# A change to a kernel

A Trainium2 kernel in raw Bass. Each change is traced through the code before it is run; then its result is given, and at the end why.

## The inputs

From the reference program:

~~~python
kernel_name = 'mk_adaln_d2_jaxref_r8_abd6d9'
~~~

The reference program's inputs, by name, type and shape:

~~~text
L0_attn_x: float32 [1, 1024, 256]
L0_attn_Wq: float32 [2048, 256]
L0_attn_Wk: float32 [512, 256]
L0_attn_Wv: float32 [512, 256]
L0_attn_Wo: float32 [256, 2048]
L0_attn_q_scale: float32 [128]
L0_attn_k_scale: float32 [128]
L0_ffn_w_gate: float32 [256, 64]
L0_ffn_w_shared_up: float32 [256, 128]
L0_ffn_w_shared_down: float32 [64, 256]
L0_ffn_w_up: float32 [64, 256, 64]
L0_ffn_w_down: float32 [64, 32, 256]
L0_c: float32 [1, 256]
L0_wmod: float32 [256, 1536]
L1_attn_log_A_diag: float32 [128]
L1_attn_B_mat: float32 [128, 256]
L1_attn_C_mat: float32 [256, 128]
L1_attn_D_vec: float32 [256]
L1_attn_ln_w: float32 [256]
L1_attn_ln_b: float32 [256]
L1_ffn_gate_weight: float32 [8, 256]
L1_ffn_gate_up_proj: float32 [8, 1024, 256]
L1_ffn_down_proj: float32 [8, 256, 512]
L1_c: float32 [1, 256]
L1_wmod: float32 [256, 1536]
~~~

## The kernel

This version passes the check below. Parts that the changes do not touch are left out, as marked.

~~~python
import concourse.bass as bass
from concourse import mybir
from contextlib import ExitStack
F32 = mybir.dt.float32
F32R = mybir.dt.float32r
BF16 = mybir.dt.bfloat16
I32 = mybir.dt.int32
U32 = mybir.dt.uint32
ALU = mybir.AluOpType
ACT = mybir.ActivationFunctionType
AX = mybir.AxisListType
P = 128
T, D = 1024, 256
NT = T // P
# ... lines 15 to 18 left out
E1, H1, TOPK1 = 8, 512, 2
EPT0 = P // H0
IT0 = E0 // EPT0
NSTATE = 128
QKV = HPG * HD + 2 * HD
PAIRS = TOPK1 * NT
SLOTS1 = P
NBE = 8
# ... lines 27 to 32 stand in the diff
NB1 = NBE + NBL
NXG = 6
NYO = 3
UNUSED = 4096
MASKED = -1e30
EPS_Q = 1e-6
EPS_LN = 1e-5
RSQRT_SEED = float(0x5F3759DF)
# ... lines 41 to 102 left out
def norm_part_at(n):
    for half in range(PHASES):
        s = n - (FIRST if half == 0 else PHASE * (half - 1))
        part = s - (5 if half % 2 or half == 0 else 8)
# ... lines 107 to 109 left out
def bank_plan():
    order, at, groups, needed, first_unit, whole_head = [], {}, 0, {}, {}, {}
    for n in range(FIRST, LAST):
        row = at.setdefault(n, [])
        def take(kind, index, detail=None):
            row.append((kind, index, detail, len(order)))
            order.append((kind, index))
        for k, u, j0, nb in prob_blocks_at(n):
            take("p", groups, (k, u, j0, nb))
# ... lines 119 to 124 left out
        for kind, index in projection_at(n):
# ... lines 126 to 147 left out
        if (m // HPG) % 2:
            free += [NP * m + 1, NP * m + 3]
        else:
            free.append(NP * m + 3)
    return base, free
# ... lines 153 to 159 stand in the diff
    def keep(name, shape, dt=F32):
        return ctx.enter_context(nc.sbuf_tensor(name, shape, dt))
    with ctx:
        x = keep("x", [P, NT, D])
        ident = keep("ident", [P, P])
# ... lines 165 to 169 left out
        iota128 = keep("iota128", [P, NB1])
        row_id = keep("row_id", [P, 1])
# ... lines 172 to 174 left out
        gates = keep("gates", [P, 4, D])
# ... lines 176 to 186 left out
        def stage(*specs):
            with ExitStack() as s:
                return [s.enter_context(nc.sbuf_tensor(name, shape, dt)) for name, shape, dt in specs]
        (hT_hi, hT_lo) = stage(("hT_hi", [P, KC, T], F32R), ("hT_lo", [P, KC, T], F32R))
        (xg, xgT, hidT, yo) = stage(
            ("xg", [P, NXG, D], F32), ("xgT", [P, 2, KC, SLOTS1], F32), ("hidT", [P, 2, H1 // P, SLOTS1], F32),
            ("yo", [P, NYO, D], F32))
        keep("under_hT", [P, 2 * KC * T])
        first_layer = ExitStack()
        def weights(name, shape, dt=F32):
            return first_layer.enter_context(nc.sbuf_tensor(name, shape, dt))
        wqkv_hi = weights("wqkv_hi", [P, KC, QKV], F32R)
        (wqkv_raw,) = stage(("wqkv_raw", [P, KC, QKV], F32))
# ... lines 200 to 213 left out
        (wo_raw,) = stage(("wo_raw", [P, HPG, D], F32))
        (wo_lo,) = stage(("wo_lo", [P, HPG, D], F32R))
        weights("under_wo", [P, HPG, D])
        (v_hi, v_lo, prob, pT_hi, pT_lo, oT_hi, oT_lo, r_sb, o_f, mx, negb, rsum, rinv, rqs, gabs) = stage(
            ("v_hi", [P, 16, HD], F32R), ("v_lo", [P, 16, HD], F32R),
            ("prob", [P, 3, T], F32),
# ... lines 220 to 224 left out
        _, wmod, _, hT_a, _, xn_a, wmod1_t = stage(
            ("beside_v", [P, 16 * 256], F32), ("wmod", [P, KC, 6 * D], F32), ("beside_pT", [P, 16 * 256], F32),
            ("hT_a", [P, KC, T], F32), ("beside_pT_lo", [P, 16 * 256], F32), ("xn_a", [P, NT, D], F32),
            ("wmod1_t", [P, KC, 6 * D], F32))
        first_layer.close()
        HT = NT // 2
        xn_h = keep("xn_h", [P, HT, D])
        hT_h = keep("hT_h", [P, KC, 512])
        key = keep("key", [P, HT, E0])
        sig = keep("sig", [P, HT, E0])
        sel = keep("sel", [P, HT, E0])
        eq = keep("eq", [P, HT, E0])
        ws = keep("ws", [P, HT, E0])
        wc = keep("wc", [P, HT, E0])
# ... lines 239 to 244 left out
        wT = keep("wT", [E0, 512])
        w_sp, wbc, fa, _, _, _, fc, hid_hi, hid_lo = stage(
            ("w_sp", [P, NW, 2, 6 * P], F32R), ("wbc", [P, NC0, 512], F32), ("fa", [P, 2, 512], F32),
            ("beside_expert", [P, 2 * 256], F32), ("last_expert", [P, 8 * 256], F32), ("beside_fa", [P, 2, 512], F32),
            ("fc", [P, 2, 512], F32), ("hid_hi", [P, 2, 512], F32R), ("hid_lo", [P, 2, 512], F32R))
# ... lines 250 to 256 stand in the diff
            ("fill_top", [P, 8], F32), ("taken", [P, E1], F32),
            ("ends", [P, 4, E1], F32), ("count_i", [P, 2, E1], I32), ("pos_i", [P, 2, PAIRS], I32),
            ("in_block", [P, PAIRS], F32), ("block_at", [P, PAIRS], F32), ("block_end", [P, NBL, E1], F32),
            ("owner", [P, NBL], F32), ("code", [P, NBL], F32), ("token_f", [P, NBL], I32), ("empty", [P, NBL], F32),
# ... lines 261 to 268 stand in the diff
        wgate1 = keep("wgate1", [P, KC, E1])
        bT = keep("bT", [P, KC, NSTATE])
        cT = keep("cT", [P, D])
        hs = keep("hs", [P, T])
        zT = keep("zT", [P, KC, 512])
# ... lines 274 to 283 left out
        ps = ctx.enter_context(nc.psum_tensor("ps", [P, 8, 512], F32))
        (setup_loaded, x_loaded, consts_ready, c_tanh, c_ready, mod_done, mod_ready, vec_step, ln_normed,
# ... lines 286 to 289 left out
         wo_scaled, y_added, kv_projected, key_sums, keys_copied, q_sums, r_spread, r_copied, o_normed) = [sem(n) for n in (
# ... lines 291 to 295 left out
            "wo_scaled y_added kv_projected key_sums keys_copied q_sums r_spread r_copied o_normed").split()]
        (gate_loaded, logits_done, logits_exp, shifted, sel_ready, counted, wc_ready,
         wc_transposed, wT_ready, wT_stored, w_ready, up_done, silu_done, gated, weighted,
         hid_hi_done, hid_lo_done, down_done, ssm_loaded, a_step, u_done, scanned, hc_done, z_ready,
         z_transposed, stored) = [sem(n) for n in (
            "gate_loaded logits_done logits_exp shifted sel_ready counted wc_ready "
            "wc_transposed wT_ready wT_stored w_ready up_done silu_done gated weighted "
            "hid_hi_done hid_lo_done down_done ssm_loaded a_step u_done scanned hc_done z_ready "
            "z_transposed stored").split()]
        w_raw_in = [sem(f"w_raw_in{b}") for b in range(NW)]
        wbc_in = [sem(f"wbc_in{b}") for b in range(NC0)]
# ... lines 307 to 319 stand in the diff
        rest_mod_loaded = sem("rest_mod_loaded")
        mod1_loaded = sem("mod1_loaded")
        mod_copied = sem("mod_copied")
        banks_marked = sem("banks_marked")
        x_in_sum = sem("x_in_sum")
        gate_up_done = sem("gate_up_done")
        places_ready = sem("places_ready")
        first_rows_stored = sem("first_rows_stored")
        c_loaded = sem("c_loaded")
        scales_loaded = sem("scales_loaded")
        x_rest_loaded = sem("x_rest_loaded")
        gates0_ready = sem("gates0_ready")
        cols_done = sem("cols_done")
        cols_copied = sem("cols_copied")
        sums_read = sem("sums_read")
        shift_ready = sem("shift_ready")
        rows_normed = sem("rows_normed")
        key_copied = sem("key_copied")
# ... lines 338 to 344 stand in the diff
            return range(4 * h, 4 * h + 4)
        block = ctx.enter_context(nc.Block())
        @block.sync
        def _(sp):
            sp.dma_start(ccol[:], c_d).then_inc(c_loaded, 16)
            sp.dma_start(wmod[:, :, 0:2 * D], wmod_d[:, 0, :, 0:2 * D]).then_inc(first_mod_loaded, 16)
            sp.dma_start(const[:], const_d).then_inc(setup_loaded, 16)
            sp.dma_start(wqkv_raw[:], w_attn_d[0]).then_inc(wqkv_raw_in, 16)
            sp.dma_start(qks[:], qk_scale_d).then_inc(scales_loaded, 16)
            sp.dma_start(wmod[:, :, 2 * D:], wmod_d[:, 0, :, 2 * D:]).then_inc(rest_mod_loaded, 16)
            sp.dma_start(wo_raw[:], w_out_d[0]).then_inc(wo_raw_in, 16)
            sp.dma_start(wmod1_t[:], wmod_d[:, 1, :, :]).then_inc(mod1_loaded, 16)
            for g in range(NG):
                if g < NG - 1:
                    sp.wait_ge(projected, g * NT + NT)
                    sp.dma_start(wqkv_raw[:], w_attn_d[g + 1]).then_inc(wqkv_raw_in, 16)
                if g > 0:
                    sp.wait_ge(wo_done, g * 4)
                    sp.dma_start(wo_raw[:], w_out_d[g]).then_inc(wo_raw_in, 16)
            def load_weights(u):
                if u >= NW:
                    sp.wait_ge(down_done, u - NW + 1)
                sp.dma_start(w_raw[:, u % NW, 1, :], ffn0_d[u % (1 + IT0)]).then_inc(w_raw_in[u % NW], 16)
            def load_gate_up(e):
                sp.dma_start(wgu[:, e, :], gate_up_d[:, e, :]).then_inc(w1_loaded, 16)
            rows0 = wt0_d.rearrange("(i e) t -> i e t", e=EPT0)
            combine_loads = [0]
            def load_combine(u):
# ... lines 373 to 375 left out
                if k >= NC0:
                    sp.wait_ge(weighted, weighted_by(k - NC0))
                sp.wait_ge(wT_stored, 16 * h + 16)
                sp.dma_start(wbc[:, k % NC0, :], rows0[i - 1][:, 512 * h:512 * h + 512].unsqueeze(1).to_broadcast(
                    [EPT0, H0, 512])).then_inc(wbc_in[k % NC0], 16)
            sp.wait_ge(scored, STEPS - PHASE)
            sp.wait_ge(square_sums, PHASES * 4)
            sp.wait_ge(key_sums, PHASES * 4)
            sp.dma_start(wgate[:], gate0_d).then_inc(gate_loaded, 16)
            for u in range(3):
                load_weights(u)
            sp.wait_ge(scored, STEPS)
            for u in range(3, 4):
                load_weights(u)
            sp.wait_ge(y_added, 4 * NG)
# ... lines 391 to 394 left out
            sp.dma_start(svec[:], ssm_vec_d).then_inc(ssm_loaded, 16)
            sp.dma_start(bT[:], bmat_d).then_inc(ssm_loaded, 16)
            sp.dma_start(cT[:], cmat_d).then_inc(ssm_loaded, 16)
            sp.dma_start(lnwb[:], lnwb_d.unsqueeze(0).to_broadcast([P, 2, D])).then_inc(ssm_loaded, 16)
            sp.dma_start(wgate1[:], gate1_d).then_inc(ssm_loaded, 16)
            for u in range(4, UNITS):
# ... lines 401 to 404 left out
                if 6 <= u < 6 + 3 * E1 and u % 3 == 0:
                    e = (u - 6) // 3
                    sp.dma_start(wdn[:, e, :, :], down1_d[:, e, :, :]).then_inc(w1_loaded, 16)
                if u == 28:
                    load_gate_up(7)
            for e in range(3):
                sp.wait_ge(down_done, UNITS - 4 + e)
                load_gate_up(e)
            sp.wait_ge(weighted, UNITS)
            load_gate_up(5)
            load_gate_up(6)
# ... lines 416 to 433 stand in the diff
            pool.wait_ge(one_ready, 1)
            def split(raw, hi, lo, raw_in, value, high, high_value, ready):
                pool.wait_ge(raw_in, value)
                nc.gpsimd.tensor_tensor(hi, raw, one[:].to_broadcast(list(raw.shape)) if len(raw.shape) == 2 else
                                        one[:].unsqueeze(2).to_broadcast(list(raw.shape)),
                                        ALU.mult).then_inc(high, 1)
                pool.wait_ge(high, high_value)
                nc.gpsimd.tensor_tensor(lo, raw, hi, ALU.subtract).then_inc(ready, 1)
            def outputs_low(m):
                pool.wait_ge(oT_hi_done, m + 1)
                nc.gpsimd.tensor_tensor(oT_lo[:, m % HPG, :], o_f[:], oT_hi[:, m % HPG, :],
                                        ALU.subtract).then_inc(oT_lo_done, 1)
            def normalise_keys(half):
                pool.wait_ge(keys_copied, 4 * half + 4)
                pool.wait_ge(qk_norm_step, half * NORM_STEPS + NORM_STEPS - 1)
                nc.gpsimd.tensor_tensor(k_f[:], k_f[:], rs_y[:, 16:20].unsqueeze(2).to_broadcast([P, 4, HD]),
                                        ALU.mult).then_inc(k_normed, 1)
            def output_weights(g):
                pool.wait_ge(gates0_ready, 1)
                pool.wait_ge(wo_raw_in, 16 * g + 16)
                nc.gpsimd.tensor_tensor(wo_raw[:], wo_raw[:], gates[:, 0:1, :].to_broadcast([P, HPG, D]),
                                        ALU.mult).then_inc(wo_scaled, 1)
                pool.wait_ge(wo_scaled, g + 1)
                split(wo_raw[:], wo_hi[:], wo_lo[:], wo_raw_in, 16 * g + 16, wo_high, g + 1, wo_ready)
            def scale_down(u):
                b = u % NW
                pool.wait_ge(w_raw_in[b], 16 * (u // NW) + 16)
                nc.gpsimd.tensor_tensor(w_raw[:, b, 1, 4 * P:], w_raw[:, b, 1, 4 * P:], gates[:, 1, :],
                                        ALU.mult).then_inc(w_scaled, 1)
            def weights_low(u):
                b = u % NW
                pool.wait_ge(w_high, u + 1)
                nc.gpsimd.tensor_tensor(w_sp[:, b, 1, :], w_raw[:, b, 1, :], w_sp[:, b, 0, :],
                                        ALU.subtract).then_inc(w_ready, 1)
            def shifted_rows(h):
                pool.wait_ge(gates1_ready, 2)
                pool.wait_ge(x_kept, 2 * h + 2)
                nc.gpsimd.tensor_tensor(x_b[:, 4 * h:4 * h + 4, :], x[:, 4 * h:4 * h + 4, :],
                                        lnwb[:, 1:2, :].to_broadcast([P, HT, D]), ALU.add).then_inc(x_shifted, 1)
            pool.wait_ge(wqkv_high, 1)
            for cols in (slice(HPG * HD, QKV), slice(0, HPG * HD)):
                nc.gpsimd.tensor_tensor(wqkv_lo[:, :, cols], wqkv_raw[:, :, cols], wqkv_hi[:, :, cols],
                                        ALU.subtract).then_inc(wqkv_ready, 1)
            normalise_keys(0)
            for g in range(NG):
# ... lines 479 to 483 left out
                if g < NG - 1:
                    split(wqkv_raw[:], wqkv_hi[:], wqkv_lo[:], wqkv_raw_in, 16 * g + 32, wqkv_high, g + 2, wqkv_ready)
# ... lines 486 to 508 left out
            def gather(b):
                if b >= NXG:
                    pool.wait_ge(xg_transposed, b - NXG + 1)
                nc.gpsimd.indirect_dma_start(
                    out=xg[:, b % NXG, :], out_offset=None, in_=first_rows1_d if b < NBE else rows1_d,
                    in_offset=bass.IndirectOffsetOnAxis(ap=token_i[:, b:b + 1], axis=0)
                ).then_inc(xg_in[b % NXG], 16)
            def scatter(b):
# ... lines 517 to 525 stand in the diff
            for b in range(NXG):
                if b == 3:
                    pool.wait_ge(ln_normed, NT + 2)
                    shifted_rows(1)
                gather(b)
            for b in range(NB1):
                scatter(b)
                if b == FIRST_LATE:
                    pool.wait_ge(slots_ready, 2)
                    pool.wait_ge(rows_stored, 32)
                    for c in range(NBE, b + NXG):
                        gather(c)
                if b + NXG < (NBE if b < FIRST_LATE else NB1):
                    gather(b + NXG)
        @block.scalar
        def _(act):
# ... lines 542 to 551 left out
            nc.scalar.activation(iota128[:], const[:, 3 * P:3 * P + NB1], ACT.Copy, scale=float(SLOTS1))
            nc.scalar.activation(row_id[:], const[:, 4 * P:4 * P + 1], ACT.Copy)
            nc.scalar.activation(iota[:], const[:, 3 * P:4 * P], ACT.Copy).then_inc(consts_ready, 1)
            def modulate_input(hf, kc):
                act.wait_ge(mod_ready, 1)
                b = 2 * hf + kc
                act.wait_ge(ln_transposed, b + 1)
                cols = hT_a[:, kc, hf * 512:hf * 512 + 512]
                nc.scalar.activation(cols, ps[:, INPUT_BANKS[hf][kc], :], ACT.Identity, bias=modc[:, 0, kc:kc + 1],
                                     scale=opc[:, 0, 2 + kc:3 + kc]).then_inc(h_full, 1)
                act.wait_ge(h_full, b + 1)
                nc.scalar.activation(hT_hi[:, kc, hf * 512:hf * 512 + 512], cols, ACT.Copy).then_inc(h_hi, 1)
# ... lines 564 to 571 left out
            rows1 = rows1_d.rearrange("(t p) d -> p t d", p=P)
            def store_rows(h, act_count):
# ... lines 574 to 579 left out
                act.dma_start(rows1[:, 4 * h:4 * h + 4, :], xn_r[:, 4 * h:4 * h + 4, :]).then_inc(rows_stored, 16)
# ... lines 581 to 589 left out
            def combine_out(h, bank):
# ... lines 591 to 595 left out
                act.dma_start(wt0_d[:, 512 * h:512 * h + 512], wT[:]).then_inc(wT_stored, 16)
# ... lines 597 to 615 left out
            def probs_high(index, detail, place):
                k, u, j0, nb = detail
# ... lines 618 to 784 left out
            for b in range(NB1 + 1):
                if b < NB1:
# ... lines 787 to 789 left out
                    nc.scalar.activation(fa1[:, b % 2, :], ps[:, GATE1, :], ACT.Silu).then_inc(fa1_done, 1)
# ... lines 791 to 803 left out
        def _(dve):
            steps = [0]
            def link(ins):
                steps[0] += 1
                ins.then_inc(vec_step, 1)
                dve.wait_ge(vec_step, steps[0])
# ... lines 810 to 846 left out
            def normalise(src, dst, tiles):
                for t in tiles:
                    nc.vector.tensor_scalar(dst[:, t % dst.shape[1], :], src(t), mv[:, t, 0:1], rs_y[:, LNC + t:LNC + t + 1],
                                            ALU.subtract, ALU.mult).then_inc(ln_normed, 1)
# ... lines 851 to 856 left out
            def input_low(count, src, kc, s):
                dve.wait_ge(h_hi, count)
                nc.vector.tensor_tensor(hT_lo[:, kc, s], src, hT_hi[:, kc, s], ALU.subtract).then_inc(h_lo, 1)
# ... lines 860 to 866 left out
            nc.vector.tensor_copy(csb[:], csil[:].unsqueeze(2).to_broadcast([P, 4, P])).then_inc(c_ready, 1)
# ... lines 868 to 878 left out
            nc.vector.tensor_scalar(opc[:, 0, 0:4], ps[:, 0, 0:4], 1.0, None, ALU.add).then_inc(mod_ready, 1)
# ... lines 880 to 887 left out
            nc.vector.tensor_scalar(opc[:, 0, 4:8], ps[:, 2, 0:4], 1.0, None, ALU.add).then_inc(cols_copied, 1)
# ... lines 889 to 922 left out
            def probs_low(index, detail, place):
                k, u, j0, nb = detail
# ... lines 925 to 928 left out
                nc.vector.tensor_tensor(pT_lo[dst],
                                        ps[:, ROTATING[place % 3], 0:nb * P].rearrange("p (j t) -> p j t", j=nb),
                                        pT_hi[dst], ALU.subtract).then_inc(pT_lo_done, 1)
            def keys_values(j, bank):
# ... lines 933 to 936 left out
                nc.vector.tensor_tensor(v_lo[:, j % 16, :], ps[:, bank, HD:2 * HD], v_hi[:, j % 16, :],
                                        ALU.subtract).then_inc(kv_copied, 1)
# ... lines 939 to 942 left out
            def queries_low(j, bank):
# ... lines 944 to 947 left out
                nc.vector.scalar_tensor_tensor(
                    qT_lo[c][:, :, t * P:(t + 1) * P], ps[:, bank, :].rearrange("p (h t) -> p h t", h=HPG),
                    qks[:, 0:1], qT_hi[c][:, :, t * P:(t + 1) * P], ALU.mult, ALU.subtract).then_inc(qT_lo_done, 1)
            def keys_low(half, bank):
                dve.wait_ge(kT_hi_done, half + 1)
                nc.vector.scalar_tensor_tensor(kT_lo[:, half % 3, :], ps[:, bank, :], qks[:, 1:2],
                                               kT_hi[:, half % 3, :], ALU.mult, ALU.subtract).then_inc(kT_lo_done, 1)
            def add_output(y, bank):
                dve.wait_ge(wo_done, y + 1)
                t0 = 2 * (y % 4)
                nc.vector.tensor_tensor(x[:, t0:t0 + 2, :], x[:, t0:t0 + 2, :],
                                        ps[:, bank, :].rearrange("p (r d) -> p r d", r=2), ALU.add).then_inc(y_added, 1)
# ... lines 960 to 970 left out
            def chosen_experts(h):
                last = top[:, 0:HT, TOPK0 - 1:TOPK0].to_broadcast([P, HT, E0])
# ... lines 973 to 995 left out
            for n in range(FIRST, LAST):
# ... lines 997 to 1057 left out
                if n == 0:
                    dve.wait_ge(cols_done, 2)
                    nc.vector.tensor_copy(modc[:, 1, :], ps[:, 3, 0:8])
                    nc.vector.tensor_scalar(opc[:, 1, :], ps[:, 3, 0:8], 1.0, None, ALU.add).then_inc(cols_copied, 1)
# ... lines 1062 to 1087 left out
            def gated_low(u):
                dve.wait_ge(hid_hi_done, u + 1)
                nc.vector.tensor_tensor(hid_lo[:, u % 2, :], fc[:, u % 2, :], hid_hi[:, u % 2, :],
                                        ALU.subtract).then_inc(hid_lo_done, 1)
# ... lines 1092 to 1102 left out
            def scan(h):
                dve.wait_ge(a_step, 2)
                dve.wait_ge(u_done, h + 1)
                nc.vector.tensor_tensor_scan(hs[:, h * 512:h * 512 + 512], a_disc[:].to_broadcast([P, 512]),
                                             ps[:, SUMS[h], :], 0.0 if h == 0 else hs[:, 511:512], ALU.mult,
                                             ALU.add).then_inc(scanned, 1)
                dve.wait_ge(scanned, h + 1)
            def state_rows(h):
                for mc in range(KC):
                    dve.wait_ge(hc_done, 2 * h + mc + 1)
                    nc.vector.scalar_tensor_tensor(zT[:, mc, :], hT_h[:, mc, :], opd[:, mc:mc + 1],
                                                   ps[:, SUMS[h] + 1 - mc, :], ALU.mult, ALU.add).then_inc(z_ready, 1)
            def state_stats(h):
                link(stats(sums_of(h), tiles_of(h), lambda t: dve.wait_ge(z_transposed, 2 * h + (t % 4) // 2 + 1)))
            def state_weighted(h):
                for t in tiles_of(h):
                    ins = nc.vector.scalar_tensor_tensor(xn_h[:, t % 4, :], sums_of(h)(t), mv[:, t, 0:1], lnwb[:, 0, :],
                                                         ALU.subtract, ALU.mult)
                link(ins)
            def state_added(h):
                dve.wait_ge(x_shifted, h + 1)
# ... lines 1124 to 1130 stand in the diff
                dve.wait_ge(logits_done, 3 + h)
                lg = ps[:, bank, 0:HT * E1].rearrange("p (t e) -> p t e", t=HT)
                link(nc.vector.reduce_max(rsm[:, 0, s], lg, AX.X))
                nc.vector.tensor_tensor(sig1[:, s, :], lg, rsm[:, 0, s].unsqueeze(2).to_broadcast(shape),
                                        ALU.subtract).then_inc(shifted, 1)
            def route(h):
                s = slice(4 * h, 4 * h + 4)
                shape = [P, HT, E1]
# ... lines 1139 to 1141 left out
                link(nc.vector.tensor_tensor(key1[:, s, :], key1[:, s, :],
                                             rsm[:, 1, s].unsqueeze(2).to_broadcast(shape), ALU.mult))
# ... lines 1144 to 1150 left out
                experts = iota[:, 0:E1].unsqueeze(1).to_broadcast(shape)
                for k in range(TOPK1):
                    ins = nc.vector.tensor_tensor(chosen[:, s, k, :], experts, topf[:, s, k:k + 1].to_broadcast(shape),
                                                  ALU.is_equal)
                link(ins)
                nc.vector.tensor_tensor(sel_b[:, s, 0:E1], chosen[:, s, 0, :], chosen[:, s, 1, :],
                                        ALU.add).then_inc(chosen_ready, 1)
                link(nc.vector.tensor_tensor(rsm[:, 2, s], top[:, s, 0], top[:, s, 1], ALU.add))
                link(nc.vector.reciprocal(rsm[:, 2, s], rsm[:, 2, s]))
                link(nc.vector.tensor_tensor(wpair[:, :, s], top[:, s, 0:TOPK1].rearrange("p t k -> p k t"),
                                             rsm[:, 2, s].unsqueeze(1).to_broadcast([P, TOPK1, HT]), ALU.mult))
            def earlier(i, tiles):
                return ps[:, ROUTE1[i], tiles[0] * E1:(tiles[-1] + 1) * E1].rearrange("p (t e) -> p t e", e=E1)
            def block_starts(sizes):
                link(nc.vector.tensor_tensor_scan(ends[:, 1, :], one[:].to_broadcast([P, E1]), sizes, 0.0, ALU.mult,
                                                  ALU.add))
                link(nc.vector.tensor_tensor(ends[:, 2, :], ends[:, 1, :], sizes, ALU.subtract))
            def early_blocks():
                dve.wait_ge(counted1, 1)
                total = ps[:, ROUTE1[0], NT * E1:(NT + 1) * E1]
# ... lines 1171 to 1187 left out
                shape = [P, HT, E1]
# ... lines 1189 to 1192 left out
            def late_blocks():
# ... lines 1194 to 1202 left out
                shape = [P, NT, E1]
# ... lines 1204 to 1206 left out
            def pair_places(nt):
                for k in range(TOPK1):
                    ins = nc.vector.tensor_tensor(placed[:, 0:nt, k, :], chosen[:, 0:nt, k, :], place1[:, 0:nt, :],
                                                  ALU.mult)
                link(ins)
                np_ = TOPK1 * nt
                link(nc.vector.reduce_sum(at_pair[:, 0:np_], placed[:, 0:nt, :, :].rearrange("p t k e -> p (t k) e"),
                                          AX.X))
                link(nc.vector.tensor_copy(pos_i[:, 0, 0:np_], at_pair[:, 0:np_]))
                link(nc.vector.tensor_scalar(pos_i[:, 1, 0:np_], pos_i[:, 0, 0:np_], SLOTS1 - 1, None,
                                             ALU.bitwise_and))
                link(nc.vector.tensor_copy(in_block[:, 0:np_], pos_i[:, 1, 0:np_]))
                link(nc.vector.tensor_tensor(block_at[:, 0:np_], at_pair[:, 0:np_], in_block[:, 0:np_], ALU.subtract))
            def pair_map(nt, nb):
                np_ = TOPK1 * nt
                link(nc.vector.tensor_tensor(block_eq[:, 0:np_, 0:nb],
                                             iota128[:, 0:nb].unsqueeze(1).to_broadcast([P, np_, nb]),
                                             block_at[:, 0:np_].unsqueeze(2).to_broadcast([P, np_, nb]), ALU.is_equal))
                nc.vector.tensor_scalar(block_hot[:, 0:np_, 0:nb], block_eq[:, 0:np_, 0:nb], row_id[:, 0:1], None,
                                        ALU.mult)
                for k in range(TOPK1):
                    pair_no = iota[:, 1 + k * NT:1 + k * NT + nt].unsqueeze(2).to_broadcast([P, nt, nb])
                    nc.vector.tensor_tensor(
                        block_hot[:, 0:np_, NBL:NBL + nb].rearrange("p (t k) n -> p t k n", k=TOPK1)[:, :, k, :],
                        block_eq[:, 0:np_, 0:nb].rearrange("p (t k) n -> p t k n", k=TOPK1)[:, :, k, :],
                        pair_no, ALU.mult)
                nc.vector.tensor_tensor(slot_hot[:, 0:np_, :], iota[:].unsqueeze(1).to_broadcast([P, np_, SLOTS1]),
                                        in_block[:, 0:np_].unsqueeze(2).to_broadcast([P, np_, SLOTS1]),
                                        ALU.is_equal).then_inc(map_ready, 1)
            def owners(nb, b0):
                link(nc.vector.tensor_tensor(block_end[:, 0:nb, :], ends[:, 1:2, :].to_broadcast([P, nb, E1]),
                                             iota128[:, 0:nb].unsqueeze(2).to_broadcast([P, nb, E1]), ALU.is_le))
                link(nc.vector.reduce_sum(owner[:, 0:nb], block_end[:, 0:nb, :], AX.X))
                nc.vector.tensor_scalar(owner_i[:, b0:b0 + nb], owner[:, 0:nb], float(E1 - 1), None,
                                        ALU.min).then_inc(owners_ready, 1)
            def slots(i, nb, b0):
                dve.wait_ge(mapped, i + 1)
                cd, hits = code[:, 0:nb], ps[:, ROUTE1[i], MAP_AT[i]:MAP_AT[i] + 2 * nb]
                link(nc.vector.tensor_copy(cd, hits[:, 0:nb]))
                link(nc.vector.scalar_tensor_tensor(cd, hits[:, nb:2 * nb], float(P), cd, ALU.mult, ALU.add))
# ... lines 1247 to 1255 stand in the diff
                    variances(tiles_of(1))
                    cubic_step(tiles_of(1))
                if u == 2:
                    newton_step(tiles_of(1))
                    shifts(tiles_of(1))
# ... lines 1261 to 1266 left out
                if u == 11:
                    expert_flags(1)
                if u == 12:
                    sigmoids(1)
                if u == 13:
# ... lines 1272 to 1277 stand in the diff
                    nc.vector.tensor_tensor(lnwb[:], lnwb[:], gates[:, 2:3, :].to_broadcast([P, 2, D]),
                                            ALU.mult).then_inc(gates1_ready, 1)
                if u == 18:
                    layer_out_stats(0)
                if u == 19:
# ... lines 1283 to 1309 left out
                if u == 33:
                    pair_places(HT)
# ... lines 1312 to 1315 left out
            def expert_hidden(b):
# ... lines 1317 to 1319 left out
                    dve.wait_ge(hid_transposed, b - 1)
                nc.vector.tensor_tensor(hid1[:, b % 2, :], fa1[:, b % 2, :], ps[:, VALUE1, :],
                                        ALU.mult).then_inc(hid1_done, 1)
            def expert_out(b):
# ... lines 1324 to 1331 stand in the diff
            variances(tiles_of(1))
            root_steps(tiles_of(1))
            shifts(tiles_of(1))
# ... lines 1335 to 1343 stand in the diff
            state_weighted(1)
            state_added(1)
            expert_hidden(1)
            expert_out(0)
# ... lines 1348 to 1362 left out
            pair_map(NT, NBL)
            expert_hidden(5)
            owners(NBL, NBE)
            expert_out(4)
            slots(1, NBL, NBE)
# ... lines 1368 to 1383 stand in the diff
                nc.tensor.matmul(out, w_hi_, m_hi, start=start, stop=False, skip_group_check=True)
                nc.tensor.matmul(out, w_hi_, m_lo, start=False, stop=False, skip_group_check=True)
                return nc.tensor.matmul(out, w_lo_, m_hi, start=False, stop=stop, skip_group_check=True)
            def transpose_input(hf):
                pe.wait_ge(ln_normed, 4 * hf + 4)
                for kc in range(KC):
                    for t in range(4):
                        ins = nc.tensor.transpose(ps[:, INPUT_BANKS[hf][kc], t * P:(t + 1) * P],
                                                  xn_a[:, 4 * hf + t, kc * P:(kc + 1) * P], ident[:])
                    ins.then_inc(ln_transposed, 1)
            def transpose_rows(rows, t0, kc, bank):
                for t in range(HT):
# ... lines 1396 to 1398 left out
            def mod_columns(w, layer, bank, col, kinds):
                for i, kind in enumerate(kinds):
                    for mc in range(KC):
                        j = col + KC * i + mc
                        for kc in range(KC):
                            ins = nc.tensor.matmul(ps[:, bank, j:j + 1],
                                                   w[kc][:, kind * D + mc * P:kind * D + (mc + 1) * P],
                                                   csil[:, 2 * layer + kc:2 * layer + kc + 1],
                                                   start=(kc == 0), stop=(kc == KC - 1), skip_group_check=True)
                return ins
            def gate_rows(w, layer, bank):
                for i, kind in enumerate((2, 5)):
                    for kc in range(KC):
                        ins = nc.tensor.matmul(ps[:, bank, i * D:(i + 1) * D], csb[:, 2 * layer + kc, :],
                                               w[kc][:, kind * D:(kind + 1) * D],
                                               start=(kc == 0), stop=(kc == KC - 1), skip_group_check=True)
# ... lines 1415 to 1454 left out
            def scores(n):
# ... lines 1456 to 1470 left out
                nc.tensor.matmul(ps[:, pair + c, kw - P:kw], ident_b[:], mask_b[:], start=False, stop=True,
                                 skip_group_check=True).then_inc(scored, 1)
            def transpose_probs(index, detail, place):
                k, u, j0, nb = detail
# ... lines 1475 to 1522 left out
            def mark_banks(h):
                for b in range(SUMS[h], SUMS[h] + 2):
                    for t in range(4):
                        ins = nc.tensor.matmul(ps[:, b, t * P:(t + 1) * P], ident_b[:], mask_b[:], start=(t == 0), stop=(t == 3),
                                               skip_group_check=True)
# ... lines 1528 to 1656 left out
            def count_pairs(h):
                pe.wait_ge(chosen_ready, h + 1)
                bank = ROUTE1[h]
                last = 4 * h + 3
# ... lines 1661 to 1712 left out
            def map_slots(i, nt, nb):
                pe.wait_ge(map_ready, i + 1)
                hits = ps[:, ROUTE1[i], MAP_AT[i]:MAP_AT[i] + 2 * nb].rearrange("p (a n) -> p a n", a=2)
                np_ = TOPK1 * nt
                for j in range(np_):
                    ins = nc.tensor.matmul(hits, slot_hot[:, j, :],
                                           block_hot[:, j, :].rearrange("p (a n) -> p a n", a=2)[:, :, 0:nb],
# ... lines 1720 to 1725 stand in the diff
            pe.wait_ge(x_kept, 4)
            both_rows(xn_h, 0, 1)
            def tokens(b):
                pe.wait_ge(xg_in[b % NXG], 16 * (b // NXG + 1))
                if b >= 1:
# ... lines 1731 to 1735 left out
            def half_up(b, e, v, bank, ready):
                for kc in range(KC):
                    c = kc * 2 * H1 + v * H1
                    ins = nc.tensor.matmul(ps[:, bank, :], xgT[:, b % 2, kc, :],
                                           wgu[:, bass.ds(e, 1), c:c + H1].rearrange("p a c -> p (a c)"),
                                           start=(kc == 0), stop=(kc == KC - 1))
                ins.then_inc(ready, 1)
            def hidden(b):
# ... lines 1744 to 1746 left out
                for c in range(H1 // P):
                    ins = nc.tensor.transpose(ps[:, HIDDEN1, c * P:(c + 1) * P], hid1[:, b % 2, c * P:(c + 1) * P], ident[:])
                ins.then_inc(hid_transposed, 1)
            def down1(b, e):
                pe.wait_ge(hidT_ready, b + 1)
                if b >= 1:
                    pe.wait_ge(y_ready, b)
                for c in range(H1 // P):
                    ins = nc.tensor.matmul(ps[:, DOWN1, 0:D], hidT[:, b % 2, c, :],
                                           wdn[:, bass.ds(e, 1), c, :].rearrange("p a d -> p (a d)"),
                                           start=(c == 0), stop=(c == H1 // P - 1))
# ... lines 1758 to 1763 stand in the diff
            for b in range(NB1 + 1):
                if b < NB1:
                    if b == NBE:
                        pe.wait_ge(owners_ready, 2)
                    e = pe.value_load(owner_i[0:1, b:b + 1], min_val=0, max_val=E1 - 1)
                    pe.wait_ge(xgT_ready, KC * (b + 1))
                    if b >= 1:
# ... lines 1771 to 1776 stand in the diff
                if b > 0:
                    hidden(b - 1)
                if b + 1 < NB1:
                    tokens(b + 1)
                if b == 4:
# ... lines 1782 to 1786 left out
                if b < NB1:
# ... lines 1788 to 1798 left out
def kernel(L0_attn_x, L0_attn_Wq, L0_attn_Wk, L0_attn_Wv, L0_attn_Wo, L0_attn_q_scale, L0_attn_k_scale,
# ... lines 1800 to 1810 left out
    for g in range(NG):
        rows = slice(g * HPG * HD, (g + 1) * HPG * HD)
        kv = slice(g * HD, (g + 1) * HD)
        cols = np.concatenate([a(L0_attn_Wq)[rows].T, a(L0_attn_Wk)[kv].T, a(L0_attn_Wv)[kv].T], axis=1)
        w_attn.append(k_on_partitions(cols))
        w_out.append(a(L0_attn_Wo)[:, rows].T.reshape(HPG, HD, D).transpose(1, 0, 2))
    def hidden_tile(gate, value, down):
        gv = np.stack([gate.reshape(KC, P, P), value.reshape(KC, P, P)], axis=1)
        return np.concatenate([gv.transpose(2, 0, 1, 3).reshape(P, 4 * P), down], axis=1)
    up = a(L0_ffn_w_shared_up)
    pad = np.zeros((D, P - HS), up.dtype)
    ffn0 = [hidden_tile(np.concatenate([up[:, HS:], pad], axis=1), np.concatenate([up[:, :HS], pad], axis=1),
                        np.concatenate([a(L0_ffn_w_shared_down), np.zeros((P - HS, D), up.dtype)], axis=0))]
# ... lines 1824 to 1827 left out
    gate_up = a(L1_ffn_gate_up_proj).transpose(0, 2, 1).reshape(E1, KC, P, 2 * H1).transpose(2, 0, 1, 3)
    down1 = a(L1_ffn_down_proj).transpose(0, 2, 1).reshape(E1, H1 // P, P, D).transpose(2, 0, 1, 3)
    n = np.arange(P)
    const = np.concatenate([np.eye(P), np.where(n[None, :] > n[:, None], MASKED, 0.0), n[:, None] < n[None, :],
                            np.broadcast_to(n, (P, P)), n[:, None]], axis=1).astype(np.float32)
    ins = {
        "x": a(L0_attn_x).reshape(T, D),
        "w_attn": np.stack(w_attn), "w_out": np.stack(w_out),
        "qk_scale": np.stack([a(L0_attn_q_scale), a(L0_attn_k_scale)], axis=1),
        "gate0": k_on_partitions(a(L0_ffn_w_gate)), "ffn0": np.stack(ffn0),
        "c": np.concatenate([a(L0_c).reshape(KC, P).T, a(L1_c).reshape(KC, P).T], axis=1),
        "wmod": np.stack([k_on_partitions(a(L0_wmod)), k_on_partitions(a(L1_wmod))], axis=1),
        "const": const,
        "ssm_vec": np.concatenate([a(L1_attn_log_A_diag)[:, None], a(L1_attn_D_vec).reshape(KC, P).T], axis=1),
        "bmat": k_on_partitions(a(L1_attn_B_mat).T), "cmat": a(L1_attn_C_mat).T,
        "lnwb": np.stack([a(L1_attn_ln_w), a(L1_attn_ln_b)]),
        "gate1": k_on_partitions(a(L1_ffn_gate_weight).T), "gate_up1": gate_up.reshape(P, E1, KC * 2 * H1),
        "down1": down1,
    }
    ins = {k: np.ascontiguousarray(v) for k, v in ins.items()}
    nc = bacc.Bacc("TRN2", target_bir_lowering=False, num_devices=1)
    aps = [nc.dram_tensor("in_" + k, v.shape, F32, kind="ExternalInput").ap() for k, v in ins.items()]
    out = nc.dram_tensor("out", (T, D), F32, kind="ExternalOutput").ap()
# ... lines 1851 to 1857 stand in the diff
~~~

## The check

Each version is built for the chip and then run in the instruction-level simulator with its race detector on. The run must end, and the outputs must be finite and agree with the reference within bounds. A version can fail by a data race, a semaphore race, a deadlock, NaN or inf, wrong values, a read of memory that it has not written, or a refusal by the build. The simulator fills memory that was never written with NaN and refuses most reads of bytes that still belong to an earlier tile.

## Change 1, to the kernel above

~~~diff
--- before.py
+++ after.py
@@ -27,6 +27,7 @@
 LEFT_OVER = 256
 FIRST_LATE = 4
 MAP_AT = (128, 256)
+WEIGHTS_AT = (320, 352)
 TOKENS1, HIDDEN1, DOWN1, GATE1, VALUE1 = 0, 1, 2, 4, 5
 ROUTE1 = (1, 3)
 NBL = (T // 2 * TOPK1 + LEFT_OVER + E1 * (SLOTS1 - 1)) // SLOTS1
@@ -153,7 +154,7 @@
 UNIT_BASE, UNIT_FREE = unit_plan()
 NORM_STEPS = 3 + 3 * NEWTON
 def program(nc, x_d, w_attn_d, w_out_d, qk_scale_d, gate0_d, ffn0_d, c_d, wmod_d, const_d,
-            ssm_vec_d, bmat_d, cmat_d, lnwb_d, gate1_d, gate_up_d, down1_d, out_d, wt0_d, rows1_d, first_rows1_d, pairs1_d):
+            ssm_vec_d, bmat_d, cmat_d, lnwb_d, gate1_d, gate_up_d, down1_d, out_d, wt0_d, rows1_d, first_rows1_d, sums1_d):
     ctx = ExitStack()
     def sem(name):
         return ctx.enter_context(nc.semaphore(name))
@@ -250,7 +251,8 @@
         (w_raw,) = stage(("w_raw", [P, NW, 2, 6 * P], F32))
         (wgu, chosen, placed, at_pair, fill, fill_key, picked, fill_top, taken,
          ends, count_i, pos_i, in_block, block_at, block_end, owner, code, token_f, empty, token_i, pair_i, owner_i,
-         wpair, fa1, hid1, _, slot_hot, block_hot, block_eq) = stage(
+         wpair, fa1, hid1, _, slot_hot, block_hot, block_eq,
+         pw_top, pw_rest, block_w, wslot, spare_row) = stage(
             ("wgu", [P, E1, KC * 2 * H1], F32),
             ("chosen", [P, NT, TOPK1, E1], F32), ("placed", [P, NT, TOPK1, E1], F32), ("at_pair", [P, PAIRS], F32),
             ("fill", [P, E1, 4], F32), ("fill_key", [P, E1, 4], F32), ("picked", [P, E1, 4], F32),
@@ -261,8 +263,8 @@
             ("token_i", [P, NB1], I32), ("pair_i", [P, NB1], I32), ("owner_i", [P, NB1], I32),
             ("wpair", [P, TOPK1, NT], F32), ("fa1", [P, 2, H1], F32), ("hid1", [P, 2, H1], F32),
             ("beside_hid_lo", [P, 1208], F32), ("slot_hot", [P, PAIRS, SLOTS1], BF16), ("block_hot", [P, PAIRS, 2 * NBL], BF16),
-            ("block_eq", [P, PAIRS, NBL], F32))
-        y_pair = stage(("y_first", [P, NT, D], F32), ("y_second", [P, NT, D], F32))
+            ("block_eq", [P, PAIRS, NBL], F32), ("pw_top", [P, NT, TOPK1], BF16), ("pw_rest", [P, 2, NT, TOPK1], F32),
+            ("block_w", [P, PAIRS, 3, NBL], BF16), ("wslot", [P, NB1], F32), ("spare_row", [P, 2], F32))
         keep("under_layers", [P, 88 * 256])
         xn_r = keep("xn_r", [P, NT, D])
         wdn = keep("wdn", [P, E1, H1 // P, D])
@@ -307,13 +309,14 @@
         w_high = sem("w_high")
         xg_in = [sem(f"xg_in{b}") for b in range(NXG)]
         yo_out = [sem(f"yo_out{b}") for b in range(NYO)]
-        y_in = [sem(f"y_in{b}") for b in range(4)]
+        x_final, x_in_sums, weights_spread, weights_mapped, weights_copied = [sem(n) for n in (
+            "x_final x_in_sums weights_spread weights_mapped weights_copied").split()]
         (w1_loaded, rows_stored, chosen_ready, counted1, map_ready, mapped, slots_ready, owners_ready, xg_transposed,
          xgT_ready, gate_done, value_done, fa1_done, hid1_done, hid_transposed, hidT_ready, expert_done,
-         y_ready, y_summed) = [sem(n) for n in (
+         y_ready) = [sem(n) for n in (
             "w1_loaded rows_stored chosen_ready counted1 map_ready mapped slots_ready owners_ready xg_transposed "
             "xgT_ready gate_done value_done fa1_done hid1_done hid_transposed hidT_ready expert_done "
-            "y_ready y_summed").split()]
+            "y_ready").split()]
         w_scaled = sem("w_scaled")
         one_ready = sem("one_ready")
         first_mod_loaded = sem("first_mod_loaded")
@@ -338,7 +341,6 @@
         x_kept = sem("x_kept")
         gates1_ready = sem("gates1_ready")
         x_shifted = sem("x_shifted")
-        x_out = sem("x_out")
         def weighted_by(k):
             return 2 + k if k < IT0 else 3 + k
         def tiles_of(h):
@@ -416,18 +418,16 @@
             sp.wait_ge(down_done, UNITS)
             load_gate_up(3)
             load_gate_up(4)
+            sums1_rows = sums1_d[0:T, :].rearrange("(t p) d -> p t d", p=P)
+            for h in range(2):
+                sp.wait_ge(x_final, h + 1)
+                sp.dma_start(sums1_rows[:, 4 * h:4 * h + 4, :], x[:, 4 * h:4 * h + 4, :]).then_inc(x_in_sums, 16)
+            sp.dma_start(sums1_d[T:T + SLOTS1, :], x[:, 0, :]).then_inc(x_in_sums, 16)
             for b in range(NYO):
                 sp.wait_ge(yo_out[b], 16 * len(range(b, NB1, NYO)))
-            pairs1 = pairs1_d.rearrange("(k t p) d -> k p t d", k=TOPK1, p=P)
-            for hf in range(2):
-                for k in range(TOPK1):
-                    sp.dma_start(y_pair[k][:, 4 * hf:4 * hf + 4, :],
-                                 pairs1[k, :, 4 * hf:4 * hf + 4, :]).then_inc(y_in[2 * hf + k], 16)
-            out_rows = out_d.rearrange("(t p) d -> p t d", p=P)
-            for hf in range(2):
-                sp.wait_ge(x_out, hf + 1)
-                sp.dma_start(out_rows[:, 4 * hf:4 * hf + 4, :], x[:, 4 * hf:4 * hf + 4, :]).then_inc(stored, 16)
-            sp.wait_ge(stored, 32)
+            sp.dma_start(out_d.rearrange("(p t) d -> p (t d)", p=P),
+                         sums1_d[0:T, :].rearrange("(p t) d -> p (t d)", p=P)).then_inc(stored, 16)
+            sp.wait_ge(stored, 16)
         @block.gpsimd
         def _(pool):
             nc.gpsimd.memset(one[:], 1.0).then_inc(one_ready, 1)
@@ -517,9 +517,13 @@
                 pool.wait_ge(y_ready, b + 1)
                 if b in (0, NBE):
                     pool.wait_ge(places_ready, 1 if b == 0 else 2)
+                if b == 0:
+                    pool.wait_ge(x_in_sums, 48)
+                else:
+                    pool.wait_ge(yo_out[(b - 1) % NYO], 16 * ((b - 1) // NYO + 1))
                 nc.gpsimd.indirect_dma_start(
-                    out=pairs1_d, out_offset=bass.IndirectOffsetOnAxis(ap=pair_i[:, b:b + 1], axis=0),
-                    in_=yo[:, b % NYO, :], in_offset=None, bounds_check=TOPK1 * T - 1, oob_is_err=False
+                    out=sums1_d, out_offset=bass.IndirectOffsetOnAxis(ap=pair_i[:, b:b + 1], axis=0),
+                    in_=yo[:, b % NYO, :], in_offset=None, compute_op=ALU.add
                 ).then_inc(yo_out[b % NYO], 16)
             pool.wait_ge(slots_ready, 1)
             pool.wait_ge(first_rows_stored, 16)
@@ -1124,7 +1128,8 @@
                 for t in tiles_of(h):
                     ins = nc.vector.scalar_tensor_tensor(x[:, t, :], xn_h[:, t % 4, :], rs_y[:, LNC + t:LNC + t + 1], x_b[:, t, :],
                                                          ALU.mult, ALU.add)
-                link(ins)
+                ins.then_inc(x_final, 1)
+                dve.wait_ge(x_final, h + 1)
             def route_shift(h, bank):
                 s = slice(4 * h, 4 * h + 4)
                 shape = [P, HT, E1]
@@ -1247,9 +1252,30 @@
                 link(nc.vector.tensor_scalar(token_f[:, 0:nb], cd, float(T - P), None, ALU.add))
                 nc.vector.tensor_scalar(token_i[:, b0:b0 + nb], token_f[:, 0:nb], (T // 2 if i == 0 else T) - 1, None,
                                         ALU.bitwise_and).then_inc(slots_ready, 1)
-                link(nc.vector.tensor_scalar(empty[:, 0:nb], cd, 0.0, float(UNUSED), ALU.is_equal, ALU.mult))
-                nc.vector.scalar_tensor_tensor(pair_i[:, b0:b0 + nb], cd, -float(P), empty[:, 0:nb], ALU.add,
-                                               ALU.add).then_inc(places_ready, 1)
+                dve.wait_ge(slots_ready, i + 1)
+                link(nc.vector.tensor_scalar(empty[:, 0:nb], cd, 0.0, spare_row[:, i:i + 1], ALU.is_equal, ALU.mult))
+                link(nc.vector.tensor_copy(cd, token_i[:, b0:b0 + nb]))
+                nc.vector.tensor_tensor(pair_i[:, b0:b0 + nb], cd, empty[:, 0:nb], ALU.add).then_inc(places_ready, 1)
+            def spread_weights(nt, nb):
+                pair_w = wpair[:, :, 0:nt].rearrange("p k t -> p t k")
+                top_part, rest, last = pw_top[:, 0:nt, :], pw_rest[:, 0, 0:nt, :], pw_rest[:, 1, 0:nt, :]
+                link(nc.vector.tensor_copy(top_part, pair_w))
+                link(nc.vector.tensor_tensor(rest, pair_w, top_part, ALU.subtract))
+                link(nc.vector.tensor_copy(top_part, rest))
+                link(nc.vector.tensor_tensor(last, rest, top_part, ALU.subtract))
+                shape = [P, nt, TOPK1, nb]
+                for part, w in enumerate((pair_w, rest, last)):
+                    ins = nc.vector.tensor_tensor(
+                        block_w[:, 0:TOPK1 * nt, part, 0:nb].rearrange("p (t k) n -> p t k n", k=TOPK1),
+                        block_eq[:, 0:TOPK1 * nt, 0:nb].rearrange("p (t k) n -> p t k n", k=TOPK1),
+                        w.unsqueeze(3).to_broadcast(shape), ALU.mult)
+                ins.then_inc(weights_spread, 1)
+            def slot_weights(i, nb, b0):
+                dve.wait_ge(weights_mapped, i + 1)
+                ws_, parts = wslot[:, b0:b0 + nb], ps[:, ROUTE1[i], WEIGHTS_AT[i]:WEIGHTS_AT[i] + 3 * nb]
+                link(nc.vector.tensor_copy(ws_, parts[:, 0:nb]))
+                link(nc.vector.tensor_tensor(ws_, parts[:, nb:2 * nb], ws_, ALU.add))
+                link(nc.vector.tensor_tensor(ws_, parts[:, 2 * nb:3 * nb], ws_, ALU.add))
             for u in range(UNITS):
                 gate(u)
                 if u == 1:
@@ -1272,6 +1298,10 @@
                     expert_weights(1)
                 if u == 14:
                     capped_weights(1, SUMS[1] + 1)
+                if u == 15:
+                    for i, size in enumerate((T // 2, T)):
+                        nc.vector.tensor_scalar(spare_row[:, i:i + 1], row_id[:], float(T - ((T - P) & (size - 1))), None,
+                                                ALU.add)
                 if u == 16:
                     dve.wait_ge(ssm_loaded, 80)
                     nc.vector.tensor_scalar(opd[:], svec[:, 1:1 + KC], 1.0, None, ALU.add)
@@ -1324,8 +1354,8 @@
                 dve.wait_ge(expert_done, b + 1)
                 if b >= NYO:
                     dve.wait_ge(yo_out[b % NYO], 16 * (b // NYO))
-                nc.vector.tensor_tensor(yo[:, b % NYO, :], ps[:, DOWN1, 0:D], gates[:, 3, :],
-                                        ALU.mult).then_inc(y_ready, 1)
+                nc.vector.scalar_tensor_tensor(yo[:, b % NYO, :], ps[:, DOWN1, 0:D], wslot[:, b:b + 1],
+                                               gates[:, 3, :], ALU.mult, ALU.mult).then_inc(y_ready, 1)
             pair_map(HT, NBE)
             layer_out_stats(1)
             slots(0, NBE, 0)
@@ -1335,9 +1365,11 @@
             dve.wait_ge(x_kept, 3)
             normalise(xt, xn_h, (4, 5))
             owners(NBE, 0)
+            spread_weights(HT, NBE)
             scan(1)
             state_rows(1)
             expert_hidden(0)
+            slot_weights(0, NBE, 0)
             state_stats(1)
             variances(tiles_of(1))
             root_steps(tiles_of(1))
@@ -1368,16 +1400,11 @@
             for b in range(6, NB1):
                 expert_hidden(b)
                 expert_out(b - 1)
+                if b == 6:
+                    spread_weights(NT, NBL)
+                if b == 7:
+                    slot_weights(1, NBL, NBE)
             expert_out(NB1 - 1)
-            for hf in range(2):
-                for k in range(TOPK1):
-                    dve.wait_ge(y_in[2 * hf + k], 16)
-                    if k:
-                        dve.wait_ge(y_summed, hf + 1)
-                    for t in range(4 * hf, 4 * hf + 4):
-                        ins = nc.vector.scalar_tensor_tensor(x[:, t, :], y_pair[k][:, t, :], wpair[:, k, t:t + 1],
-                                                             x[:, t, :], ALU.mult, ALU.add)
-                    ins.then_inc(x_out if k else y_summed, 1)
         @block.tensor
         def _(pe):
             def three(out, w_hi_, w_lo_, m_hi, m_lo, start, stop):
@@ -1720,6 +1747,13 @@
                                            start=(j == 0),
                                            stop=(j == np_ - 1), skip_group_check=True)
                 ins.then_inc(mapped, 1)
+            def map_weights(i, nt, nb):
+                pe.wait_ge(weights_spread, i + 1)
+                sums = ps[:, ROUTE1[i], WEIGHTS_AT[i]:WEIGHTS_AT[i] + 3 * nb].rearrange("p (a n) -> p a n", a=3)
+                for j in range(TOPK1 * nt):
+                    ins = nc.tensor.matmul(sums, slot_hot[:, j, :], block_w[:, j, :, 0:nb], start=(j == 0),
+                                           stop=(j == TOPK1 * nt - 1), skip_group_check=True)
+                ins.then_inc(weights_mapped, 1)
             map_slots(0, HT, NBE)
             pe.wait_ge(rows_normed, 18)
             pe.wait_ge(ln_normed, NT + 2)
@@ -1758,6 +1792,7 @@
                 ins.then_inc(expert_done, 1)
             tokens(0)
             state_in(1)
+            map_weights(0, HT, NBE)
             pe.wait_ge(owners_ready, 1)
             pe.wait_ge(w1_loaded, 16 * 2 * E1)
             before = None
@@ -1771,6 +1806,8 @@
                         pe.wait_ge(fa1_done, b)
                     if b == 6:
                         map_slots(1, NT, NBL)
+                    if b == 8:
+                        map_weights(1, NT, NBL)
                     half_up(b, e, 0, GATE1, gate_done)
                 if b == 0:
                     state_out(1)
@@ -1851,7 +1888,7 @@
     wt0 = nc.dram_tensor("combine0", (E0, T), F32, kind="Internal").ap()
     rows1 = nc.dram_tensor("rows1", (T, D), F32, kind="Internal").ap()
     first_rows1 = nc.dram_tensor("first_rows1", (T // 2, D), F32, kind="Internal").ap()
-    pairs1 = nc.dram_tensor("pairs1", (TOPK1 * T, D), F32, kind="Internal").ap()
-    program(nc, *aps, out, wt0, rows1, first_rows1, pairs1)
+    sums1 = nc.dram_tensor("sums1", (T + SLOTS1, D), F32, kind="Internal").ap()
+    program(nc, *aps, out, wt0, rows1, first_rows1, sums1)
     r = run_bass_kernel_spmd(nc, [{"in_" + k: v for k, v in ins.items()}], core_ids=[0])
     return r.results[0]["out"].reshape(1, T, D)
~~~

### Trace

1. Hunks in order.
- `WEIGHTS_AT = (320, 352)`: PSUM columns in banks `ROUTE1 = (1, 3)`.
- `program` signature: `pairs1_d` becomes `sums1_d`.
- Stage list: adds `pw_top, pw_rest, block_w, wslot, spare_row`; drops `y_pair`.
- Semaphores: adds `x_final, x_in_sums, weights_spread, weights_mapped, weights_copied`; drops `y_in, y_summed, x_out`.
- SP: stores `x` into `sums1_d` plus 128 spare rows; the output becomes one DRAM copy.
- Pool `scatter`: accumulating indirect DMA, serialised through `yo_out`.
- `state_added`: increments `x_final` in place of `link`.
- `slots`: new `pair_i`; new functions `spread_weights` and `slot_weights`.
- Unit 15: writes `spare_row`.
- `expert_out`: multiplies by `wslot`.
- DVE tail: `spread_weights(HT, NBE)` after `owners`, `slot_weights(0, NBE, 0)` after `expert_hidden(0)`, the late pair at b = 6 and 7; the final sum is removed.
- PE: `map_weights`, called before the block loop and at b = 8.
- Host: `sums1` has 1152 rows.

2. Constants. `NBL = (1024 + 256 + 1016) // 128 = 17`, `NBE = 8`, `NB1 = 25`. Early maps use bank 1 columns 128..143; late maps use bank 3 columns 256..289. Early weights use bank 1 columns 320..343; late weights use bank 3 columns 352..402. No column ranges overlap, and each result fits a bank.

3. Space. Before the change the `wgu` stage is 87,996 bytes by summing its shapes (65,536 of it `wgu`). New entries are 32 + 128 + 1632 + 100 + 8 = 1900, giving 89,896. `under_layers` is 88*256*4 = 90,112. Raw bytes fit with 216 to spare. Padding by the allocator could use that, but its alignment is not printed, so this stays undecided and no fault rests on it.

4. Does `pair_i` stay inside 1152 rows? For an empty slot `cd` is 0, `token_f` is 896, and `token_i` is 896 & 511 = 384 (early) or 896 (late). `spare_row` is `row_id` + 640 or `row_id` + 128, so the sum is 1024 + row, at most 1151. A real code gives `(k*8+t)*128+row`, masked to the token. Within a block each token occurs once per expert, and spare rows differ by partition, so indices are unique, as the Trainium skill's DMA page demands of an accumulating scatter. `dve.wait_ge(slots_ready, i + 1)` covers the `token_i` read.

5. Is the accumulation ordered? `scatter(0)` waits `x_in_sums` 48, the full total of three DMAs. `scatter(b)` waits `yo_out[(b-1)%3]` for its predecessor: b = 1 waits `yo_out[0]` ≥ 16; b = 8 waits `yo_out[1]` ≥ 48; b = 24 waits `yo_out[2]` ≥ 128. The skill's DMA page says only a full completion wait protects an accumulate, and issues accumulation from GpSimd; both hold. SP waits all the `yo_out` totals before the output copy. The spare rows are finite copies of `x[:, 0, :]`, issued after `x_final` 2.

6. Can `x_final` stall? `state_added(1)` stands before `expert_hidden(1)` and depends on no scatter. Pool's first gathers precede `scatter(0)`. `expert_out(3)` waits `yo_out[0]` ≥ 16 from `scatter(0)`, which needs only `y_ready`, the places and `x_in_sums`. No cycle is printed here.

7. `spread_weights`: `pair_w`, `rest` and `last` form a three-part bf16 split; each product is stored in bf16 and the three sums are added in `slot_weights`. Dependent steps use `link`. In `slot_weights` the second and third instructions take one PSUM tensor and one SBUF tensor, which is legal. `expert_out` also has only one PSUM tensor input.

8. Late pair. DVE at b = 6 runs `spread_weights(NT, NBL)`, raising `weights_spread` to 2. At b = 7 DVE waits `weights_mapped` 2. PE issues `map_weights(1)` at its b = 8, after `down1(6)` and the value half of block 7, both of which DVE needs first. `expert_out(7)` follows on DVE and PE's `down1(7)` waits `hidT_ready` 8, which goes back to `hid1_done` 8 from `expert_hidden(7)`, and `y_ready` 7, so nothing cycles. `expert_out(8)` comes after `wslot[:, 8]` is written. Overwriting `slot_hot` and `block_w` is safe because `slot_weights(0)` already waited for `weights_mapped` 1. Bank 3 is not among `TOKENS1, HIDDEN1, DOWN1, GATE1, VALUE1 = 0, 1, 2, 4, 5`.

9. Early pair: who else owns bank 1? `HIDDEN1 = 1` and `ROUTE1[0] = 1`. `hidden(0)` on PE writes `ps[:, HIDDEN1, c * P:(c + 1) * P]` for c = 0..3, all 512 columns, including 320..343. What keeps that behind the DVE reads of `slot_weights(0)`?
- DVE order: `state_rows(1)`, then `expert_hidden(0)` with `.then_inc(hid1_done, 1)`, then `slot_weights(0, NBE, 0)`, which reads `parts[:, 0:8]`, `[8:16]`, `[16:24]` in bank 1.
- PE order: `map_weights(0, HT, NBE)`, block 0's gate half, `state_out(1)`, block 0's value half, block 1's gate half, then `hidden(0)`.

10. Waits PE meets before `hidden(0)`. At b = 1: `xgT_ready` and, in the changed loop, `fa1_done` ≥ 1, which ACT raises. The producer that `hidden(0)` needs is `hid1`, signalled by `hid1_done` = 1. That increment belongs to the DVE instruction before the three bank-1 reads, so it says nothing about them. `slot_weights` itself only raises `vec_step` through `link`, a semaphore private to DVE's own chain in the printed code. `weights_copied`, which by name would signal this read, is created and neither incremented nor awaited in any printed line of the change.

11. Could a later DVE signal order it indirectly? The next DVE signals to PE are `hid1_done` 2 from `expert_hidden(1)` and `y_ready` 1 from `expert_out(0)`; both come after `slot_weights(0)`. `expert_out(0)` waits `expert_done` 1, which requires `down1(0)`, which requires `hidT_ready` 1, which requires `hidden(0)`. So `hidden(0)` cannot be made to wait for `y_ready` 1 without a cycle. Lines 1744 to 1746, the head of `hidden`, are left out; they are untouched by the diff, and none of the new semaphores can appear there. The old bank-1 reads of `slots(0, NBE, 0)` stood before `expert_hidden(0)`, so `hid1_done` covered them. The new reads have no such cover.

12. Consequence. After `hid1_done` reaches 1, PE may start transposes into bank 1 while DVE makes three linked reads of the same bank. The skill's PSUM page says TensorE write and VectorE read in one bank and quadrant at once is a collision, even at disjoint columns; here the columns overlap as well. If the transposes win, `wslot` would take hidden activations, but the unordered pair exists on every schedule.

13. Remaining places. `map_weights(0)` overwrites bank 1 only after `weights_spread` 1, later than the early map reads, all linked. Its `start` flag clears written-bits of finished groups only. `spare_row` is written at unit 15 and read many completed DVE instructions later.

14. Weighing. DRAM accumulation, indices and late weights close. The riskiest new access, `slot_weights(0)` reading bank 1 after `expert_hidden(0)` has released `hidden(0)`, has no ordering. Wrong values would follow only on some timings, so the forecast is a data race on PSUM bank 1.

Verdict before the run: it fails with a data race (chance of passing: 10 in 100).

### Result

The version read memory that it had not written, or went out of bounds.

~~~text
RuntimeError: Attempt to read data for sbuf tensor spare_row (id: 136) accessed memory that's potentially conflicting with
  - xn_r (line 162, 
~~~

## Trying a fix

The message says that a read of `spare_row` touches bytes that also belong to `xn_r`; its list of conflicts is cut. Step 3 left this space undecided. `under_layers` reserves 88*256*4 = 90,112 bytes, and `xn_r` is kept right after it. With every tensor rounded up to 32 bytes (inferred: the old filler then ends at exactly 81,920), the old stage takes 88,192. The change adds 32 + 128 + 1632 + 128 + 32, which gives 90,144, so `spare_row` starts at 90,112, the first byte of `xn_r`. The added `("spare_row", [P, 2], F32)` set it off. The repair can fit two columns without more room: `wslot` uses 100 of its 128 bytes, and 108 still fit. Steps 9 to 12 found a separate hazard on bank 1, mended by running `slot_weights(0, NBE, 0)` before `expert_hidden(0)`.

~~~diff
--- before.py
+++ after.py
@@ -253,5 +253,5 @@
          ends, count_i, pos_i, in_block, block_at, block_end, owner, code, token_f, empty, token_i, pair_i, owner_i,
          wpair, fa1, hid1, _, slot_hot, block_hot, block_eq,
-         pw_top, pw_rest, block_w, wslot, spare_row) = stage(
+         pw_top, pw_rest, block_w, wslot) = stage(
             ("wgu", [P, E1, KC * 2 * H1], F32),
             ("chosen", [P, NT, TOPK1, E1], F32), ("placed", [P, NT, TOPK1, E1], F32), ("at_pair", [P, PAIRS], F32),
@@ -265,5 +265,5 @@
             ("beside_hid_lo", [P, 1208], F32), ("slot_hot", [P, PAIRS, SLOTS1], BF16), ("block_hot", [P, PAIRS, 2 * NBL], BF16),
             ("block_eq", [P, PAIRS, NBL], F32), ("pw_top", [P, NT, TOPK1], BF16), ("pw_rest", [P, 2, NT, TOPK1], F32),
-            ("block_w", [P, PAIRS, 3, NBL], BF16), ("wslot", [P, NB1], F32), ("spare_row", [P, 2], F32))
+            ("block_w", [P, PAIRS, 3, NBL], BF16), ("wslot", [P, NB1 + 2], F32))
         keep("under_layers", [P, 88 * 256])
         xn_r = keep("xn_r", [P, NT, D])
@@ -1254,5 +1254,5 @@
                                         ALU.bitwise_and).then_inc(slots_ready, 1)
                 dve.wait_ge(slots_ready, i + 1)
-                link(nc.vector.tensor_scalar(empty[:, 0:nb], cd, 0.0, spare_row[:, i:i + 1], ALU.is_equal, ALU.mult))
+                link(nc.vector.tensor_scalar(empty[:, 0:nb], cd, 0.0, wslot[:, NB1 + i:NB1 + i + 1], ALU.is_equal, ALU.mult))
                 link(nc.vector.tensor_copy(cd, token_i[:, b0:b0 + nb]))
                 nc.vector.tensor_tensor(pair_i[:, b0:b0 + nb], cd, empty[:, 0:nb], ALU.add).then_inc(places_ready, 1)
@@ -1301,5 +1301,5 @@
                 if u == 15:
                     for i, size in enumerate((T // 2, T)):
-                        nc.vector.tensor_scalar(spare_row[:, i:i + 1], row_id[:], float(T - ((T - P) & (size - 1))), None,
+                        nc.vector.tensor_scalar(wslot[:, NB1 + i:NB1 + i + 1], row_id[:], float(T - ((T - P) & (size - 1))), None,
                                                 ALU.add)
                 if u == 16:
@@ -1369,6 +1369,6 @@
             scan(1)
             state_rows(1)
+            slot_weights(0, NBE, 0)
             expert_hidden(0)
-            slot_weights(0, NBE, 0)
             state_stats(1)
             variances(tiles_of(1))
~~~

The stage now ends at 90,112 bytes under 32-byte rounding, exactly where `xn_r` starts, and the two spare columns are disjoint from the 25 weights. The swap puts the bank 1 reads before `hid1_done` reaches 1. It adds no cycle, because PE issues `map_weights(0, HT, NBE)` before block 0. The risks are a different rounding, a left-out user of bank 1, or a fault in the scatter chain or late weights that the early stop hid. Chance of passing: 77 in 100.

The patched version passed the check.

The run confirms the space repair and shows no race in the new order; it was not run on a chip. The patch cures the message's fault, leaving no bytes spare at 32-byte rounding. With the swap, block 0's `expert_hidden(0)` also stands behind the wait for `weights_mapped` 1. It was not tested alone, so the bank 1 hazard is not proven. `weights_copied` stays unused in the printed lines.

## Why change 1 failed

The deciding rule comes from the code, and the message confirms it: a staged tensor must end inside its reservation, because the stage's bytes are free again at once, unless what is kept behind the reservation is not in use while the tensor holds its data. Before the change the rounded stage left 1,920 bytes. A chip would likely be harmed (not run): if `xn_r` is filled between unit 15 and `slots`, empty slots get indices from its data, and the DMA page says repeated indices lose addends.

The trace in hindsight. Step 3 went wrong. Its raw sums, 87,996 and 89,896, are right, but it closed with "its alignment is not printed, so this stays undecided". A margin of 216 bytes over 34 tensors, most of them small, needed a test with a likely alignment. At 32 bytes the seven tensors of 68 or 100 bytes already in the stage gain 196, and `wslot` 28 more. The printed shapes and the order of the stage list were enough for that.

Steps 9 to 12 named a second fault, the reads of `slot_weights(0, NBE, 0)` after `hid1_done` has been raised. No run shows it, since the failing run stopped first and the patched version has the calls swapped. Step 12's "on every schedule" rests on `hidden` having no other wait that covers those reads, and its head is left out. Step 14 ranked this race first without settling step 3.

To carry over. When tensors are appended to a staged overlay behind a fixed-size reservation, add up the stage with each tensor rounded to a likely alignment, and see which tensor the reservation's end cuts and what is kept after it.
